# A change to a kernel

A Trainium2 kernel in raw Bass. Each change is traced through the code before it is run; then its result is given, and at the end why.

## The inputs

From the reference program:

~~~python
kernel_name = 'mk_cond_resid_d4_seqx_r8_c07b4d'
~~~

The reference program's inputs, by name, type and shape:

~~~text
x: float32 [32, 32, 256]
itok_B_1_198: int32 [32]
itok_B_0_6: int32 [32]
itok_Bx257_0_4111: int32 [32, 257]
itok_B_37_3939: int32 [32]
itok_B_0_15: int32 [32]
L0_cond_weights: float32 [200, 32, 32]
L1_cond_W: float32 [256, 256]
L1_cond_A: float32 [8, 16, 256]
L1_cond_Bm: float32 [8, 256, 16]
L1_cond_scalings: float32 [8]
L2_cond_Wq: float32 [256, 256]
L2_cond_Wk: float32 [128, 256]
L2_cond_Wv: float32 [128, 256]
L2_cond_Wo: float32 [256, 256]
L2_cond_q_norm_scale: float32 [32]
L2_cond_k_norm_scale: float32 [32]
L2_cond_k_blocks: float32 [4112, 4, 16, 32]
L2_cond_v_blocks: float32 [4112, 4, 16, 32]
L3_cond_W: float32 [16, 256, 256]
L3_cond_b: float32 [16, 256]
~~~

## The kernel

This version passes the check below. Parts that the changes do not touch are left out, as marked.

~~~python
from contextlib import ExitStack
import numpy as np
import concourse.bass as bass
from concourse import mybir
from concourse.alu_op_type import AluOpType as ALU
ACT = mybir.ActivationFunctionType
AX = mybir.AxisListType
F32 = mybir.dt.float32
BF16 = mybir.dt.bfloat16
I32 = mybir.dt.int32
P = 128
B, T, D = 32, 32, 256
KC = D // P
B4 = P // T
NT = B // B4
H, G, HD = 8, 4, 32
GS = H // G
KV = G * HD
BLOCK, WINDOW, NBLK = 16, 128, 257
SLOTS = 257
NPOOL = 16 * NBLK
SCALE = float(D) ** -0.5
EPS = 1e-6
THETA = 10000.0
ADAPTERS, RANK = 8, 16
EXPERTS = 16
NCOND = 200
KEYS = 160
KB = KEYS - P
WB = 11
WROWS = WB * BLOCK
SEQ_U = 11
UNITS = [(0, 11), (11, 11), (22, 10)]
NW = 3
NWI = B * NW
NEW0 = 0
WIN0 = NEW0 + B * T
NROWS = WIN0 + B * WROWS
BIG = 1e30
TURN, PV = 6, 7
KEEP_O, PROJECT, KEEP_X3, LAYER3, RESULT = (PV + i for i in (1, 1, 2, 2, 3))
TAIL = RESULT + 1
AHEAD = 10
TWO_PI_HI = 6.28125
TWO_PI_MID = 0.0019350051879882812
TWO_PI_LO = 2 * np.pi - TWO_PI_HI - TWO_PI_MID
ROUND = 12582912.0
PI_SAFE = 3.1415925
EARLY = ("unit_seq", "unit_blk", "unit_row", "wr_seq", "wr_blk", "wr_row", "in_tile", "quad", "inv")
LATE = ("ident",)
# ... lines 51 to 75 left out
        self.at, self.data, n = {}, [], 0
# ... lines 77 to 86 left out
def program(nc, x, cond, adapter_idx, table, kv_lens, expert_ids, W0, W1, A1, B1, s1, Wq, Wk, Wv, Wo, q_norm, k_norm,
# ... lines 88 to 90 left out
    def sb(name, shape, dt=F32):
        return ctx.enter_context(nc.sbuf_tensor(name, shape, dt))
    def sem(name):
        return ctx.enter_context(nc.semaphore(name))
    with ctx:
        mix_rows = nc.dram_tensor("mix_rows", [B * T, T], F32).ap()
        kv_rows = nc.dram_tensor("kv_rows", [NROWS, 2 * KV], F32).ap()
        cst = sb("cst", [P, cols.width])
        def C(name, parts=P, a=0, b=None):
            lo, hi = cols.at[name]
            return cst[0:parts, lo + a:(hi if b is None else lo + b)]
# ... lines 102 to 110 left out
        AT = sb("AT", [P, KC, P])
        BT = sb("BT", [P, D])
        xin = sb("xin", [P, NT, D])
# ... lines 114 to 129 left out
        warm = sb("warm", [P, 2])
        blk = sb("blk", [P, 3, BLOCK * KV])
        qsq, qcs, qsn = (blk[:, i, :].rearrange("p (n c) -> p n c", n=NT) for i in range(3))
        blkp = sb("blkp", [P, 2, BLOCK * KV])
        lens_i = sb("lens_i", [P, B + 1], I32)
        cond_i = sb("cond_i", [B, 1], I32)
# ... lines 136 to 148 left out
        diag = sb("diag", [P, 4, P])
        hit = sb("hit", [P, B * WB])
        later = sb("later", [P, NWI])
        wr = sb("wr", [P, 4, BLOCK])
        bits_i = sb("bits_i", [P, 4], I32)
        bits = sb("bits", [P, 4])
        rows = sb("rows", [B, 3, WROWS])
        rowA = sb("rowA", [P, B], I32)
        rowB = sb("rowB", [P, NT], I32)
        scal = sb("scal", [P, 1])
        amask = sb("amask", [P, B])
        pos = sb("pos", [P, NT])
        ang = sb("ang", [P, NT, 2, HD // 2])
        turns = sb("turns", [P, NT, 2, HD // 2])
        trig = sb("trig", [P, NT, 2, HD // 2])
        ns = sb("ns", [P, 2, 2, HD])
        rot = sb("rot", [P, 2, 2, NT, HD])
        hi = sb("hi", [P, B])
        sel8 = sb("sel8", [P, NT, B4])
        mask = sb("mask", [P, B, KEYS], BF16)
        kvA_own = sb("kvA", [P, B // 2, 2 * KV])
        over_blkp = blkp[:, :, :].rearrange("p i c -> p (i c)").rearrange("p (b c) -> p b c", c=2 * KV)
        kvA = lambda b, c: kvA_own[:, b, c] if b < B // 2 else over_blkp[:, b - B // 2, c]
        kvB_own = sb("kvB", [P, NT // 2, 2 * KV])
        VBD = xin[:, 0:4, :].rearrange("p n c -> p (n c)").rearrange("p (g b c) -> p g b c", g=2, b=B4)
        kvB = lambda g, c: kvB_own[:, g, c] if g < NT // 2 else xin[:, g, c]
        KT = sb("KT", [P, 2, B4, KEYS])
        QT = sb("QT", [P, NT, B4, GS * T])
        S = sb("S", [P, 2, 2, KEYS])
        pr = sb("pr", [P, 2, 2, B4, KEYS])
        prB = sb("prB", [P, 2, 2, B4, KB])
        nb = sb("nb", [P, 4, 2])
        rs = sb("rs", [P, 8, 2])
        ri = sb("ri", [P, 8, 2])
        PTA = sb("PTA", [P, 3, 2, P])
        PTB = sb("PTB", [P, 2, 2, P])
        oT = sb("oT", [P, 2, B4, GS, T])
        x3T = sb("x3T", [P, 2, KC, P])
        NE = 8
        We_own = sb("We", [P, NE // 2, KC, D])
        over_kvn = kvn[:, :, :].rearrange("p n c -> p (n c)").rearrange("p (e c o) -> p e c o", e=NE // 2, c=KC)
        We = lambda b: (We_own if b % NE < NE // 2 else over_kvn)[:, b % (NE // 2), :, :]
        be = sb("be", [P, 2, D])
        res = nat[:, :, 0, :]
        over_kvA = kvA_own[:, :, :].rearrange("p b c -> p (b c)").rearrange("p (i c) -> p i c", i=2)
        blk_src = [blk[:, 0, :], blk[:, 1, :], blk[:, 2, :], over_kvA[:, 0, :], over_kvA[:, 1, :],
                   kvn[:, :, :].rearrange("p n c -> p (n c)")]
        blk_dst = [blkp[:, 0, :], blkp[:, 1, :], QT[:, :, :, :].rearrange("p n b c -> p (n b c)"),
                   We_own[:, :, :, :].rearrange("p e c o -> p (e c o)"), blk[:, 2, :], over_kvA[:, 0, :]]
        bank = [ctx.enter_context(nc.psum_tensor(f"bank{i}", [P, 512], F32)) for i in range(8)]
        s_cst0 = sem("cst_early_loaded")
        s_cst, s_lens, s_cond, s_adp, s_ids, s_x = (sem(f"{n}_loaded") for n in ("cst", "lens", "cond", "adp", "ids", "x"))
        s_scal, s_norms, s_wo_l, s_wop = (sem(n) for n in ("scal_loaded", "norms_loaded", "wo_loaded", "wo_permuted"))
# ... lines 202 to 205 left out
        s_mixg, s_mixs, s_mixw = sem("mix_gathered"), sem("mix_in_scratch"), sem("mix_loaded")
        s_kn, s_ksin, s_qn, s_qsin, s_pb = (sem(n) for n in ("k_scaled", "k_sines_ready", "q_scaled", "q_sines_ready", "tail_probs_ready"))
        s_bl = [sem(f"blocks_loaded{i}") for i in range(6)]
        s_perm = [sem(f"blocks_permuted{i}") for i in range(6)]
        s_winw = [sem(f"window_written{i}") for i in range(6)]
        s_neww = sem("new_rows_written")
        s_diag, s_brd, s_inr, s_cnt, s_val, s_nrow, s_rowf, s_rowT, s_rowi = (
            sem(n) for n in ("diagonals_ready", "blocks_broadcast", "writers_ready", "overwrites_counted", "valid_ready",
                             "new_row_found", "key_rows_ready", "key_rows_turned", "key_rows_int"))
        s_wt, s_wtA, s_wtD = sem("weights_turned"), sem("weights_kept_act"), sem("weights_kept_dve")
        s_mix = sem("mix_ready")
        s_l0, s_x1A, s_x1D = sem("mix_done"), sem("x1_kept_act"), sem("x1_kept_dve")
        s_xa, s_xas, s_l1, s_x2 = sem("down_done"), sem("down_kept"), sem("layer1_done"), sem("x2_kept")
        s_am = sem("adapter_mask_ready")
        s_kvp, s_kvk, s_qp, s_qk = sem("kv_projected"), sem("kv_kept"), sem("q_projected"), sem("q_kept")
        s_an, s_tr, s_rt = sem("angles_ready"), sem("trig_ready"), sem("rotation_ready")
        s_ss, s_rt2, s_nstep, s_kready, s_qready = (
            sem(n) for n in ("sums_ready", "roots_ready", "norm_step", "k_ready", "q_ready"))
        s_hi, s_dist, s_mask = sem("middles_ready"), sem("distances_ready"), sem("masks_ready")
        dist = lambda g: pr[:, g % 2, g // 2 % 2, :, :]
        s_kvA = [sem(f"kvA_loaded{i}") for i in range(B)]
        s_kvB = [sem(f"kvB_loaded{i}") for i in range(NT)]
        s_kt, s_kta, s_ktb = sem("k_turned"), sem("kA_kept"), sem("kB_kept")
        s_qtr, s_qt = sem("q_turned"), sem("qT_kept")
        s_vbd = sem("v_diagonal_ready")
        s_sc, s_mx, s_exp, s_ri, s_pn = (sem(n) for n in (
            "scores_ready", "max_ready", "exp_ready", "inverse_ready", "probs_ready"))
        s_pt, s_pts, s_pv, s_ot = sem("probs_turned"), sem("probs_kept"), sem("pv_done"), sem("o_kept")
        s_wo, s_x3, s_l3, s_res = sem("wo_done"), sem("x3_kept"), sem("layer3_done"), sem("result_ready")
        s_we = [sem(f"expert_loaded{i}") for i in range(NE)]
        s_be = [sem(f"expert_bias_loaded{i}") for i in range(2)]
        s_out = [sem(f"output_written{i}") for i in range(2)]
        k_heads = lambda h: kvn[:, 4 * h:4 * h + 4, 0:KV].rearrange("p n (h e) -> p n h e", e=HD)
        q_heads = lambda h: qn[:, 4 * h:4 * h + 4, :].rearrange("p n (h e) -> p n h e", e=HD)
        of_half = lambda t, h: t[:, 4 * h:4 * h + 4, :].rearrange("p n (h e) -> p n h e", e=HD)
        k_sq, k_sin = (lambda h: of_half(ksq, h)), (lambda h: of_half(ksn, h))
        q_sq, q_cos, q_sin = (lambda h: of_half(qsq, h)), (lambda h: of_half(qcs, h)), (lambda h: of_half(qsn, h))
        table_of = lambda j, k, h, nh: rot[:, j, k, 4 * h:4 * h + 4, :].unsqueeze(2).broadcast_to([P, 4, nh, HD])
        turned = lambda m: m // B4 * (B4 + 1) + m % B4 + 2
        block = ctx.enter_context(nc.Block())
        pool_k = k_blocks.rearrange("n g o d -> n (g o d)")
        pool_v = v_blocks.rearrange("n g o d -> n (g o d)")
        LOADS = [(u, kv) for u in range(3) for kv in range(2)]
        def permutation(i):
            n = UNITS[LOADS[i][0]][1] * WB
            return (blk_src[i][0:n, :].rearrange("p (g o d) -> p g o d", g=G, o=BLOCK),
                    blk_dst[i][0:n, :].rearrange("p (o g d) -> p g o d", o=BLOCK, g=G))
        out_rows = out.rearrange("b t d -> (b t) d").rearrange("(n p) d -> n p d", p=P)
        @block.sync
        def _(sp):
            sp.dma_start(cond_i[:, :], cond.unsqueeze(1)).then_inc(s_cond, 16)
            sp.dma_start(lens_i[:, 0:B], kv_lens.partition_broadcast(P)).then_inc(s_lens, 16)
            sp.dma_start(cst[:, 0:cols.early], consts[:, 0:cols.early]).then_inc(s_cst0, 16)
            sp.dma_start(nat[:, :, 0, :], W1.rearrange("(c p) d -> p c d", p=P)).then_inc(s_w1, 16)
            for j in range(2):
                sp.dma_start(xin[:, 4 * j:4 * j + 4, :],
                             x.rearrange("b c t -> (b c) t").rearrange("(n p) t -> p n t", p=P)[:, 4 * j:4 * j + 4, :]) \
                    .then_inc(s_x, 16)
            sp.wait_ge(s_mixg, 16)
            sp.dma_start(mix_rows.rearrange("(b c) d -> b (c d)", c=T), mixg).then_inc(s_mixs, 16)
            sp.wait_ge(s_mixs, 16)
            sp.dma_start(mixw[:, :, :], mix_rows.rearrange("(n p) d -> p n d", p=P)).then_inc(s_mixw, 16)
            sp.dma_start(nat[:, 0, 2, :], Wk).then_inc(s_kvw, 16)
            sp.dma_start(nat[:, 1, 2, :], Wv).then_inc(s_kvw, 16)
            sp.dma_start(nat[:, :, 1, :], Wq.rearrange("(c p) d -> p c d", p=P)).then_inc(s_qw, 16)
            for i in (2, 0, 3, 4, 1, 5):
                u, kv = LOADS[i]
                b0, nb_ = UNITS[u]
                n = nb_ * WB
                sp.wait_ge(s_perm[i], 1)
                r0 = WIN0 + b0 * WROWS
                dst = kv_rows[r0:r0 + n * BLOCK, kv * KV:(kv + 1) * KV].rearrange("(p o) c -> p o c", o=BLOCK)
                sp.dma_start(dst, blk_dst[i][0:n, :].rearrange("p (o c) -> p o c", o=BLOCK)).then_inc(s_winw[i], 16)
            for h in range(2):
                sp.wait_ge(s_kready, h + 1)
                r0 = NEW0 + 4 * h * P
                sp.dma_start(kv_rows[r0:r0 + 4 * P, :].rearrange("(j p) c -> p j c", p=P),
                             kvn[:, 4 * h:4 * h + 4, :]).then_inc(s_neww, 16)
            sp.wait_ge(s_ids, 16)
            sp.wait_ge(s_winw[3], 16)
            def expert(b):
                g = b // B4
                if b >= NE:
                    sp.wait_ge(s_l3, (b - NE) // B4 + 1)
                if g >= 2 and b % B4 == 0:
                    sp.wait_ge(s_res, g - 1)
                if b == NE // 2:
                    sp.wait_ge(s_neww, 32)
                e = sp.value_load(ids_i[0:1, b:b + 1], min_val=0, max_val=EXPERTS - 1)
                sp.dma_start(We(b), W3[bass.ds(e, 1), :, :].rearrange("e (c p) o -> p (e c) o", p=P)) \
                    .then_inc(s_we[b % NE], 16)
                sp.dma_start(be[T * (b % B4):T * (b % B4) + T, g % 2, :],
                             b3[bass.ds(e, 1), :].rearrange("e o -> (e o)").partition_broadcast(T)).then_inc(s_be[g % 2], 16)
            for b in range(NE):
                expert(b)
            nxt = NE
            for g in range(NT):
                while nxt < B and (nxt - NE) // B4 <= g and not (nxt % B4 == 0 and nxt // B4 - 1 > g):
                    expert(nxt)
                    nxt += 1
                sp.wait_ge(s_res, g + 1)
                sp.dma_start(out_rows[g], res[:, g % 2, :]).then_inc(s_out[g % 2], 16)
            assert nxt == B
            for j in range(2):
                sp.wait_ge(s_out[j], 16 * NT // 2)
        @block.gpsimd
        def _(pool):
            pool.memset(ones[:, :], 1.0).then_inc(s_set, 1)
            pool.memset(lens_i[:, B:B + 1], 0).then_inc(s_set, 1)
            pool.memset(eps[:, :], EPS).then_inc(s_set, 1)
            pool.wait_ge(s_cond, 16)
            pool.indirect_dma_start(out=mixg, out_offset=None, in_=W0.rearrange("s c d -> s (c d)"),
                                    in_offset=bass.IndirectOffsetOnAxis(ap=cond_i[:, :], axis=0)).then_inc(s_mixg, 16)
            pool.wait_ge(s_tidx, 1)
            table_1 = table.rearrange("b s -> (b s)").unsqueeze(1)
            for u in range(4):
                n = UNITS[u][1] * WB if u < 3 else NWI
                pool.indirect_dma_start(out=tab_i[0:n, u:u + 1], out_offset=None, in_=table_1,
                                        in_offset=bass.IndirectOffsetOnAxis(ap=tidx_i[0:n, u:u + 1], axis=0)).then_inc(s_tab, 16)
            pool.wait_ge(s_wo_l, 16)
            for oc in range(KC):
                pool.tensor_copy(wo_s[:, oc, :].rearrange("p (s g d) -> p g s d", s=GS, g=G),
                                 nat[:, oc, 3, :].rearrange("p (g s d) -> p g s d", g=G, s=GS)).then_inc(s_wop, 1)
            pool.wait_ge(s_tab, 64)
            def load_blocks(i):
                u, kv = LOADS[i]
                n = UNITS[u][1] * WB
                pool.indirect_dma_start(out=blk_src[i][0:n, :], out_offset=None, in_=(pool_k, pool_v)[kv],
                                        in_offset=bass.IndirectOffsetOnAxis(ap=tab_i[0:n, u:u + 1], axis=0)).then_inc(s_bl[i], 16)
            for i in range(5):
                load_blocks(i)
            pool.wait_ge(s_mixs, 16)
            load_blocks(5)
            for i in (0, 1):
                src, dst = permutation(i)
                pool.wait_ge(s_bl[i], 16)
                pool.tensor_copy(dst, src).then_inc(s_perm[i], 1)
            for h in range(2):
                pool.wait_ge(s_kn, h + 1)
                pool.tensor_tensor(k_sin(h), k_heads(h), table_of(1, 1, h, G), ALU.mult).then_inc(s_ksin, 1)
            def gather_b(g):
                pool.indirect_dma_start(out=kvB(g, slice(0, 2 * KV)), out_offset=None, in_=kv_rows,
                                        in_offset=bass.IndirectOffsetOnAxis(ap=rowB[:, g:g + 1], axis=0)) \
                    .then_inc(s_kvB[g], 16)
            def gather_a(b):
                if b % B4 == 0:
                    gather_b(b // B4)
                pool.indirect_dma_start(out=kvA(b, slice(0, 2 * KV)), out_offset=None, in_=kv_rows,
                                        in_offset=bass.IndirectOffsetOnAxis(ap=rowA[:, b:b + 1], axis=0)).then_inc(s_kvA[b], 16)
            pool.wait_ge(s_l0, 4)
            pool.wait_ge(s_rowi, 5)
            for i in range(6):
                pool.wait_ge(s_winw[i], 16)
            pool.wait_ge(s_neww, 32)
            for b in range(AHEAD):
                gather_a(b)
            pool.wait_ge(s_cst0, 16)
            for n in range(B + 2):
                if n % B4 == 3 and n // B4 < NT:
                    g = n // B4
                    pool.wait_ge(s_kvB[g], 16)
                    if g >= 2:
                        pool.wait_ge(s_pv, B4 * (g - 1))
                    pool.tensor_tensor(VBD[:, g % 2, :, :],
                                       kvB(g, slice(KV, 2 * KV)).unsqueeze(1).broadcast_to([P, B4, KV]),
                                       C("quad").unsqueeze(2).broadcast_to([P, B4, KV]), ALU.mult).then_inc(s_vbd, 1)
                if n >= 2:
                    k = n - 2
                    pool.wait_ge(s_ri, k + 1)
                    pool.tensor_tensor(prB[:, k // B4 % 2, :, k % B4, :], pr[:, k // B4 % 2, :, k % B4, P:KEYS],
                                       ri[:, k % 8, :].unsqueeze(2).broadcast_to([P, 2, KB]), ALU.mult).then_inc(s_pb, 1)
                if n + AHEAD < B:
                    gather_a(n + AHEAD)
        @block.scalar
        def _(act):
            act.dma_start(cst[:, cols.early:], consts[:, cols.early:]).then_inc(s_cst, 16)
            act.dma_start(natA[:, :], A1.rearrange("n r d -> (n r) d")).then_inc(s_ab, 16)
            for oc in range(KC):
                act.dma_start(natB[:, oc, :].rearrange("p (n r) -> p n r", r=RANK),
                              B1[:, oc * P:(oc + 1) * P, :].rearrange("n o r -> o n r")).then_inc(s_ab, 16)
            act.dma_start(adp_i[:, :], adapter_idx.partition_broadcast(P)).then_inc(s_adp, 16)
            act.dma_start(scal[:, :], s1.unsqueeze(1).broadcast_to([ADAPTERS, RANK])).then_inc(s_scal, 16)
            for j, w in enumerate((q_norm, k_norm)):
                act.dma_start(ns[:, j, 0, :], w.partition_broadcast(P)).then_inc(s_norms, 16)
            act.dma_start(ids_i[:, :], expert_ids.unsqueeze(0)).then_inc(s_ids, 16)
            act.dma_start(nat[:, :, 3, :], Wo.rearrange("(c p) d -> p c d", p=P)).then_inc(s_wo_l, 16)
            def keep_weights(nth, src, dst):
                act.wait_ge(s_wt, nth)
                act.copy(dst[:, :, :], bank[src][:, :].rearrange("p (c o) -> p c o", c=2)).then_inc(s_wtA, 1)
            keep_weights(1, 0, W1T)
            for h in range(2):
                act.wait_ge(s_l0, 2 * h + 1)
                act.copy(x1T[:, 0, 512 * h:512 * h + 512], bank[(5, 0)[h]][:, :]).then_inc(s_x1A, 1)
            keep_weights(3, 4, WoT)
            for i in (2, 3):
                src, dst = permutation(i)
                act.wait_ge(s_bl[i], 16)
                act.copy(dst, src).then_inc(s_perm[i], 1)
            keep_weights(4, 2, WkvT)
            def distances(g):
                if g == 0:
                    act.wait_ge(s_hi, 1)
                if g >= 4:
                    act.wait_ge(s_mask, g - 3)
                for j in range(B4):
                    act.activation(dist(g)[:, j, :], C("iota"), ACT.Square, bias=hi[:, B4 * g + j:B4 * g + j + 1]) \
                        .then_inc(s_dist, 1)
# ... lines 413 to 415 left out
            act.activation(warm[:, 0:1], eps[:, 0:1], ACT.Sqrt)
            act.wait_ge(s_cst0, 16)
            act.wait_ge(s_cst, 16)
            distances(0)
            distances(1)
            act.wait_ge(s_perm[5], 1)
            for t in range(NT // 2):
                act.wait_ge(s_kvp, t + 1)
                b_ = bank[1 + t][:, :].rearrange("p (j c) -> p j c", j=2)
                act.copy(kvn[:, 2 * t:2 * t + 2, :], b_).then_inc(s_kvk, 1)
                act.activation(ksq[:, 2 * t:2 * t + 2, :], b_[:, :, 0:KV], ACT.Square).then_inc(s_kvk, 1)
                if t % 2:
                    h = t // 2
                    act.wait_ge(s_ss, h + 1)
                    act.activation(rstdk[:, 4 * h:4 * h + 4, :], ssk[:, 4 * h:4 * h + 4, :], ACT.Sqrt,
                                   bias=eps[:, 0:1], scale=1.0 / HD).then_inc(s_rt2, 1)
                    distances(2 + h)
            act.wait_ge(s_perm[0], 1)
            act.wait_ge(s_perm[1], 1)
            act.wait_ge(s_winw[4], 16)
            for t in range(NT // 2):
# ... lines 437 to 440 left out
                if t % 2:
# ... lines 442 to 446 left out
                    act.activation(rstd[:, 4 * h:4 * h + 4, :], ssq[:, 4 * h:4 * h + 4, :], ACT.Sqrt,
                                   bias=eps[:, 0:1], scale=1.0 / HD).then_inc(s_rt2, 1)
                    if h == 0:
                        distances(4)
                        distances(5)
            act.activation(warm[:, 1:2], eps[:, 0:1], ACT.Exp)
            def keep_q(h):
                for i in range(2):
                    act.wait_ge(s_qtr, 2 * h + i + 1)
                    if h == 0 and i == 0:
                        act.wait_ge(s_winw[2], 16)
                    for j in range(2):
                        act.copy(QT[:, 4 * h + 2 * i + j, :, :].rearrange("p b (s t) -> p s b t", s=GS),
                                 bank[((5, 6), (0, 7))[h][i]][:, j * D:j * D + D].rearrange("p (s b t) -> p s b t", s=GS, b=B4)) \
                            .then_inc(s_qt, 1)
            def keep_kb(g):
                act.wait_ge(s_kt, 2 * g + 2)
                if g >= 2:
                    act.wait_ge(s_sc, 2 * B4 * (g - 1))
                act.copy(KT[:, g % 2, :, P:KEYS], bank[1][:, 0:P].rearrange("p (b r) -> p b r", b=B4)).then_inc(s_ktb, 1)
            def keep_probs(seq):
                g, j = divmod(seq, B4 + 1)
                act.wait_ge(s_pt, seq + 1)
                if j == 0:
                    if g >= 2:
                        act.wait_ge(s_pv, B4 * (g - 1))
                    dst = PTB[:, g % 2, :, :]
                else:
                    m = B4 * g + j - 1
                    if m >= 3:
                        act.wait_ge(s_pv, m - 2)
                    dst = PTA[:, m % 3, :, :]
                act.copy(dst, bank[5 + seq % 2][:, 0:2 * P].rearrange("p (u r) -> p u r", u=2)).then_inc(s_pts, 1)
# ... lines 480 to 482 left out
            for n in range(B + TURN):
                if n < B:
                    act.wait_ge(s_mx, 2 * n + 2)
                    if n >= 2 * B4:
                        m = n - 2 * B4
                        act.wait_ge(s_pt, turned(m))
                        act.wait_ge(s_pb, m + 1)
                    for u in range(2):
                        act.activation(pr[:, n // B4 % 2, u, n % B4, :], S[:, n % 2, u, :], ACT.Exp,
# ... lines 492 to 501 left out
        def _(dve):
            ix = [0]
            def step(ins):
                ix[0] += 1
                ins.then_inc(s_ix, 1)
                dve.wait_ge(s_ix, ix[0])
# ... lines 508 to 517 left out
            step(cp(slot[:, :, :], slot_i[:, :, :]))
            dve.wait_ge(s_cst0, 16)
            step(tt(sel[:, 0:3, 0:SEQ_U], slot[:, 0, :].rearrange("p (u b) -> p u b", b=SEQ_U),
                    C("unit_seq").unsqueeze(1).broadcast_to([P, 3, SEQ_U]), ALU.mult))
# ... lines 522 to 529 left out
            step(tt(hi[:, :], lens[:, 0:B], first[:, 0:B], ALU.subtract))
            ts(hi[:, :], hi[:, :], -1.0, (WINDOW - 1) / 2, ALU.mult, ALU.add).then_inc(s_ix, 1)
            ix[0] += 1
            dve.wait_ge(s_ix, ix[0])
# ... lines 534 to 538 left out
            for k in range(2):
                tt(ang[:, :, k, :], pos[:, :].unsqueeze(2).broadcast_to([P, NT, HD // 2]),
                   C("inv").unsqueeze(1).broadcast_to([P, NT, HD // 2]), ALU.mult).then_inc(s_ix, 1)
            ix[0] += 2
            dve.wait_ge(s_ix, ix[0])
# ... lines 544 to 553 left out
            def masks(g):
                dve.wait_ge(s_dist, B4 * (g + 1))
                ts(mask[:, B4 * g:B4 * g + B4, :], dist(g), (WINDOW / 2) ** 2, -BIG, ALU.is_ge, ALU.mult).then_inc(s_mask, 1)
            dve.wait_ge(s_wt, 2)
            cp(AT[:, :, :], bank[1][:, 0:D].rearrange("p (c o) -> p c o", c=KC)).then_inc(s_wtD, 1)
            cp(BT[:, :], bank[1][:, D:2 * D]).then_inc(s_wtD, 1)
            for h in range(2):
# ... lines 561 to 563 left out
                for t in range(4 * h, 4 * h + 4):
                    tt(mix[:, t, :].rearrange("p (q d) -> p q d", q=B4),
                       mixw[:, t, :].unsqueeze(1).broadcast_to([P, B4, T]),
                       C("quad").unsqueeze(2).broadcast_to([P, B4, T]), ALU.mult).then_inc(s_ix, 1)
                ix[0] += 4
                dve.wait_ge(s_ix, ix[0])
                tt(mix[:, n4, :], mix[:, n4, :], ident.unsqueeze(1).broadcast_to([P, 4, P]), ALU.add).then_inc(s_mix, 1)
            dve.wait_ge(s_adp, 16)
            dve.wait_ge(s_scal, 16)
            step(cp(amask[:, :], adp_i[:, :]))
            ts(amask[:, :], amask[:, :], C("adapter"), scal[:, 0:1], ALU.is_equal, ALU.mult).then_inc(s_am, 1)
            def scale_down(h):
                dve.wait_ge(s_xa, h + 1)
                tt(xaT[:, 512 * h:512 * h + 512].rearrange("p (b t) -> p b t", t=T),
                   bank[2 + h][:, :].rearrange("p (b t) -> p b t", t=T),
                   amask[:, 16 * h:16 * h + 16].unsqueeze(2).broadcast_to([P, 16, T]), ALU.mult).then_inc(s_xas, 1)
            def residual(k):
                oc, h = k % 2, k // 2
                dve.wait_ge(s_l1, k + 1)
                if k == 0:
                    dve.wait_ge(s_x1A, 2)
                    dve.wait_ge(s_x1D, 2)
                tt(x2T[:, oc, 512 * h:512 * h + 512], bank[(4, 5, 6, 0)[k]][:, :],
                   x1T[:, oc, 512 * h:512 * h + 512], ALU.add).then_inc(s_x2, 1)
            def permute(i, source_of):
                src, dst = permutation(i)
                dve.wait_ge(s_bl[i], 16)
                dve.wait_ge(s_perm[source_of], 1)
                cp(dst, src).then_inc(s_perm[i], 1)
# ... lines 593 to 598 left out
            for u in range(4):
                n = UNITS[u][1] * WB if u < 3 else NWI
                ts(diag[0:n, u, 0:n], C("ident", n, 0, n), tab[0:n, u:u + 1], None, ALU.mult).then_inc(s_diag, 1)
            for h in range(2):
                dve.wait_ge(s_l0, 2 * h + 2)
# ... lines 604 to 611 left out
            stt(later[0:NWI, :], bank[7][0:NWI, B * WB:B * WB + NWI], tab[0:NWI, 3:4], C("later", NWI),
                ALU.is_equal, ALU.mult).then_inc(s_inr, 1)
            ts(hit[0:NWI, :], bank[7][0:NWI, 0:B * WB], tab[0:NWI, 3:4], None, ALU.is_equal).then_inc(s_inr, 1)
            dve.wait_ge(s_am, 1)
            scale_down(0)
            dve.wait_ge(s_cnt, 1)
            step(stt(wr[0:NWI, 1, :], bank[7][0:NWI, 448:448 + BLOCK], 0.0, wr[0:NWI, 2, :], ALU.is_equal, ALU.mult))
            tt(wr[0:NWI, 3, :], wr[0:NWI, 1, :], wr[0:NWI, 0, :], ALU.mult).then_inc(s_val, 1)
            scale_down(1)
            step(tt(sel[0:B, 1, 0:B], slot[0:B, 1, 0:B], C("ident", B, 0, B), ALU.mult))
# ... lines 622 to 629 left out
            for k in (1, 2, 3):
                ts(bits[0:B, k:k + 1], bits[0:B, k:k + 1], 1.0 / (1 << k), None, ALU.mult).then_inc(s_ix, 1)
            ix[0] += 3
            dve.wait_ge(s_ix, ix[0])
# ... lines 634 to 637 left out
            for kc in range(KC):
                cp(WqT[:, kc, :, :].rearrange("p s (g d) -> p s g d", g=G),
                   bank[3][:, kc * D:(kc + 1) * D].rearrange("p (g s d) -> p s g d", g=G, s=GS)).then_inc(s_wtD, 1)
            dve.wait_ge(s_nrow, 1)
            step(stt(rows[:, 0, :], bank[7][0:B, 0:WROWS], 0.0, C("win_row", B), ALU.is_equal, ALU.mult))
# ... lines 643 to 658 left out
            for j in range(2):
                for k in range(2):
                    for hf in range(2):
                        e = slice(HD // 2 * hf, HD // 2 * hf + HD // 2)
                        tt(rot[:, j, k, :, e], trig[:, :, 1 - k, :],
                           ns[:, j, k, e].unsqueeze(1).broadcast_to([P, NT, HD // 2]), ALU.mult).then_inc(s_rt, 1)
            dve.wait_ge(s_rt, 8)
            nstep = [0]
            def nlink(ins):
                nstep[0] += 1
                ins.then_inc(s_nstep, 1)
                dve.wait_ge(s_nstep, nstep[0])
            def norm_rotate(j, h, nh, heads, sq, cosp, sinp, ss, rr, kept, scaled, sin_done, done):
                def sums():
                    dve.wait_ge(s_kvk if j else s_qk, kept)
                    dve.tensor_reduce(ss[:, 4 * h:4 * h + 4, :], sq, AX.X, ALU.add).then_inc(s_ss, 1)
                def scale():
                    dve.wait_ge(s_rt2, h + 1 if j else h + 3)
                    nlink(dve.reciprocal(rr[:, 4 * h:4 * h + 4, :], rr[:, 4 * h:4 * h + 4, :]))
                    tt(heads, heads, rr[:, 4 * h:4 * h + 4, :].unsqueeze(3).broadcast_to([P, 4, nh, HD]), ALU.mult).then_inc(scaled, 1)
                def cosines():
                    dve.wait_ge(scaled, h + 1)
                    nlink(tt(cosp, heads, table_of(j, 0, h, nh), ALU.mult))
                def sines():
                    if j == 0:
                        tt(sinp, heads, table_of(0, 1, h, nh), ALU.mult).then_inc(sin_done, 1)
                def add_halves():
                    e0, e1 = slice(0, HD // 2), slice(HD // 2, HD)
                    dve.wait_ge(sin_done, h + 1)
                    tt(heads[:, :, :, e0], cosp[:, :, :, e0], sinp[:, :, :, e1], ALU.add).then_inc(s_nstep, 1)
                    tt(heads[:, :, :, e1], cosp[:, :, :, e1], sinp[:, :, :, e0], ALU.add).then_inc(s_nstep, 1)
                    nstep[0] += 2
                    dve.wait_ge(s_nstep, nstep[0])
                    dve.sem_inc(done, 1)
# ... lines 693 to 697 left out
            SUMS, BY_ROOT, COS, SIN, ADD = range(5)
# ... lines 699 to 704 left out
            for q in range(B4):
                ts(rowB[T * q:T * q + T, :], bank[7][0:KB, 240:240 + B].rearrange("p (n b) -> p n b", b=B4)[:, :, q],
                   1.0, None, ALU.subtract).then_inc(s_rowi, 1)
            k_part[0][ADD]()
# ... lines 709 to 718 left out
            q_part[0][COS]()
            q_part[0][SIN]()
            q_part[0][ADD]()
            q_part[1][SUMS]()
            for g in range(NT // 2, NT):
                masks(g)
            def keep_k(g):
                dve.wait_ge(s_kt, 2 * g + 1)
                if g >= 2:
                    dve.wait_ge(s_sc, 2 * B4 * (g - 1))
                cp(KT[:, g % 2, :, 0:P], bank[1][:, :].rearrange("p (b r) -> p b r", b=B4)).then_inc(s_kta, 1)
            q_part[1][BY_ROOT]()
            q_part[1][COS]()
            q_part[1][SIN]()
            q_part[1][ADD]()
            keep_k(0)
            dve.wait_ge(s_mask, NT)
            def normalise(n):
                dve.wait_ge(s_exp, 2 * n + 2)
                dve.reciprocal(ri[:, n % 8, :], rs[:, n % 8, :]).then_inc(s_ri, 1)
                dve.wait_ge(s_ri, n + 1)
                for u in range(2):
                    e_ = pr[:, n // B4 % 2, u, n % B4, 0:P]
                    ts(e_, e_, ri[:, n % 8, u:u + 1], None, ALU.mult).then_inc(s_pn, 1)
            for n in range(B + TAIL):
                if n < B:
                    if n >= 2:
                        dve.wait_ge(s_exp, 2 * n - 2)
                    for u in range(2):
                        dve.wait_ge(s_sc, 2 * n + u + 1)
                        dve.tensor_tensor_reduce(S[:, n % 2, u, :], bank[2 + (2 * n + u) % 3][:, 0:KEYS], mask[:, n, :],
                                                 -SCALE, 3e38, ALU.add, ALU.min, nb[:, n % 4, u:u + 1]).then_inc(s_mx, 1)
                k = n - KEEP_O
                if 0 <= k < B and k % B4 == B4 - 1:
                    g = k // B4
                    dve.wait_ge(s_pv, k + 1)
                    if g >= 2:
                        dve.wait_ge(s_wo, g - 1)
                    cp(oT[:, g % 2, :, :, :].rearrange("p b s t -> p b (s t)"),
                       bank[0][:, 0:D].rearrange("p (b c) -> p b c", b=B4)).then_inc(s_ot, 1)
                if 2 <= n < B + 2:
                    normalise(n - 2)
                if n % B4 == 0 and n // B4 + 1 < NT:
                    keep_k(n // B4 + 1)
                k = n - KEEP_X3
                if 0 <= k < B and k % B4 == B4 - 1:
                    g = k // B4
                    dve.wait_ge(s_wo, g + 1)
                    if g >= 2:
                        dve.wait_ge(s_l3, g - 1)
                    tt(x3T[:, g % 2, :, :], bank[7][:, 0:D].rearrange("p (c r) -> p c r", c=KC),
                       x2T[:, :, g * P:(g + 1) * P], ALU.add).then_inc(s_x3, 1)
                k = n - RESULT
                if 0 <= k < B and k % B4 == B4 - 1:
                    g = k // B4
                    dve.wait_ge(s_l3, g + 1)
                    dve.wait_ge(s_be[g % 2], 16 * B4 * (g // 2 + 1))
                    if g >= 2:
                        dve.wait_ge(s_out[g % 2], 16 * (g // 2))
                    tt(res[:, g % 2, :], bank[7][:, D:2 * D], be[:, g % 2, :], ALU.add).then_inc(s_res, 1)
        @block.tensor
        def _(pe):
            mm, tr = pe.matmul, pe.transpose
            pe.wait_ge(s_cst, 16)
            def turn_square(j, src, m, waits):
                for s, v in waits:
                    pe.wait_ge(s, v)
                for kc in range(KC):
                    for oc in range(KC):
                        c0 = kc * D + oc * P
                        i_ = tr(bank[j][:, c0:c0 + P], src[:, oc, m, kc * P:(kc + 1) * P], ident)
                i_.then_inc(s_wt, 1)
# ... lines 791 to 797 left out
            for h in range(2):
                pe.wait_ge(s_mix, h + 1)
                pe.wait_ge(s_x, 16 * (h + 1)) if h == 0 else pe.wait_ge(s_x, 32)
                if h == 0:
                    pe.wait_ge(s_x, 32)
# ... lines 803 to 817 left out
            def down(h):
                pe.wait_ge(s_x1A, h + 1)
                pe.wait_ge(s_x1D, h + 1)
                for kc in range(KC):
                    i_ = mm(bank[2 + h][:, :], AT[:, kc, :], x1T[:, kc, 512 * h:512 * h + 512], start=(kc == 0), stop=(kc == KC - 1))
                i_.then_inc(s_xa, 1)
# ... lines 824 to 832 left out
            pe.wait_ge(s_inr, 2)
            mm(bank[7][0:NWI, 448:448 + BLOCK], later[0:NWI, :], wr[0:NWI, 2, :], start=True, stop=True).then_inc(s_cnt, 1)
            def layer1(k):
                oc, h = k % 2, k // 2
                o = bank[(4, 5, 6, 0)[k]]
                for kc in range(KC):
                    mm(o[:, :], W1T[:, kc, oc * P:(oc + 1) * P], x1T[:, kc, 512 * h:512 * h + 512], start=(kc == 0), stop=False)
                pe.wait_ge(s_xas, h + 1)
                mm(o[:, :], BT[:, oc * P:(oc + 1) * P], xaT[:, 512 * h:512 * h + 512], start=False, stop=True).then_inc(s_l1, 1)
            def project_kv(h):
                pe.wait_ge(s_x2, 2 * (h + 1))
                pe.wait_ge(s_xas, 2)
                for t in range(4 * h, 4 * h + 4):
                    for kc in range(KC):
                        i_ = mm(bank[1 + t // 2][:, (t % 2) * D:(t % 2) * D + D], x2T[:, kc, t * P:(t + 1) * P], WkvT[:, kc, :],
                                start=(kc == 0), stop=(kc == KC - 1))
                    if t % 2:
                        i_.then_inc(s_kvp, 1)
# ... lines 851 to 866 left out
            tr(bank[7][:, 200:200 + B], rows[:, 1, 0:P], ident[0:B, 0:B])
            tr(bank[7][0:KB, 240:240 + B], rows[:, 1, P:KEYS], ident[0:B, 0:B]).then_inc(s_rowT, 1)
            layer1(3)
            project_kv(1)
# ... lines 871 to 880 left out
            def turn_q(h):
                pe.wait_ge(s_qready, h + 1)
                for i in range(2):
                    for j in range(2):
                        for c in range(GS):
                            i_ = tr(bank[((5, 6), (0, 7))[h][i]][:, j * D + c * P:j * D + c * P + P],
                                    qn[:, 4 * h + 2 * i + j, c * KV:(c + 1) * KV], ident)
                    i_.then_inc(s_qtr, 1)
            def turn_ka(g):
                if g >= 1:
                    pe.wait_ge(s_ktb, g)
                else:
                    pe.wait_ge(s_kvk, NT)
                for j in range(B4):
                    b = B4 * g + j
                    pe.wait_ge(s_kvA[b], 16)
                    i_ = tr(bank[1][:, j * P:(j + 1) * P], kvA(b, slice(0, KV)), ident)
                i_.then_inc(s_kt, 1)
            def turn_kb(g):
                pe.wait_ge(s_kta, g + 1)
                pe.wait_ge(s_kvB[g], 16)
                tr(bank[1][:, 0:P], kvB(g, slice(0, KV)), ident).then_inc(s_kt, 1)
            def scores(n):
                g, j = divmod(n, B4)
# ... lines 905 to 908 left out
                for u in range(2):
# ... lines 910 to 912 left out
                    for k in range(2):
                        h = slice(HD * (2 * u + k), HD * (2 * u + k) + HD)
                        i_ = mm(bank[2 + i % 3][GS * T * k:GS * T * k + GS * T, 0:KEYS], QT[h, g, j, :], KT[h, g % 2, j, :],
                                start=True, stop=True)
                    i_.then_inc(s_sc, 1)
            def turn_probs(seq):
                g, j = divmod(seq, B4 + 1)
                if j == 0:
                    pe.wait_ge(s_pb, B4 * (g + 1))
                else:
                    pe.wait_ge(s_pn, 2 * (B4 * g + j))
                if seq >= 2:
                    pe.wait_ge(s_pts, seq - 1)
                else:
                    pe.wait_ge(s_qt, NT // 2)
                for u in range(2):
                    src = prB[:, g % 2, u, :, :].rearrange("p b r -> p (b r)") if j == 0 else pr[:, g % 2, u, j - 1, 0:P]
                    i_ = tr(bank[5 + seq % 2][:, u * P:(u + 1) * P], src, ident)
                i_.then_inc(s_pt, 1)
            def pv(n):
                g, j = divmod(n, B4)
                pe.wait_ge(s_pts, g * (B4 + 1) + j + 2)
                if j == 0:
                    if g:
                        pe.wait_ge(s_ot, g)
                    else:
                        pe.wait_ge(s_qt, NT)
                pe.wait_ge(s_vbd, g + 1)
                for k in range(G):
                    o = bank[0][HD * k:HD * k + HD, j * GS * T:(j + 1) * GS * T]
                    c = slice(GS * T * (k % 2), GS * T * (k % 2) + GS * T)
                    v = slice(KV + HD * k, KV + HD * k + HD)
                    mm(o, kvA(n, v), PTA[:, n % 3, k // 2, c], start=True, stop=False)
                    i_ = mm(o, VBD[:, g % 2, j, HD * k:HD * k + HD], PTB[:, g % 2, k // 2, c], start=False, stop=True)
                i_.then_inc(s_pv, 1)
            def project(g):
                pe.wait_ge(s_ot, g + 1)
                if g:
                    pe.wait_ge(s_res, g)
                else:
                    pe.wait_ge(s_qt, NT)
                for oc in range(KC):
                    for s in range(GS):
                        i_ = mm(bank[7][:, oc * P:(oc + 1) * P], WoT[:, s, oc * P:(oc + 1) * P], oT[:, g % 2, :, s, :],
                                start=(s == 0), stop=(s == GS - 1))
                i_.then_inc(s_wo, 1)
            def layer3(g):
                pe.wait_ge(s_x3, g + 1)
                o = bank[7][:, D:2 * D]
                for kc in range(KC):
                    mm(o[:, kc * P:(kc + 1) * P], x3T[:, g % 2, kc, :], ident, start=(kc == 0), stop=False, skip_group_check=True)
                for j in range(B4):
                    b = B4 * g + j
                    pe.wait_ge(s_we[b % NE], 16 * (b // NE + 1))
                    for kc in range(KC):
                        i_ = mm(o[T * j:T * j + T, :], x3T[:, g % 2, kc, T * j:T * j + T], We(b)[:, kc, :],
                                start=False, stop=(kc == KC - 1), skip_group_check=True)
                i_.then_inc(s_l3, 1)
            for h in range(2):
# ... lines 972 to 975 left out
            for n in range(B + TAIL):
                if n + 1 < B:
                    scores(n + 1)
                if n % B4 == 0 and n // B4 + 1 < NT:
                    turn_ka(n // B4 + 1)
                if n % B4 == 1 and n // B4 + 1 < NT:
                    turn_kb(n // B4 + 1)
                m = n - TURN
# ... lines 984 to 989 left out
                k = n - PROJECT
                if 0 <= k < B and k % B4 == B4 - 1:
                    project(k // B4)
                k = n - LAYER3
                if 0 <= k < B and k % B4 == B4 - 1:
                    layer3(k // B4)
_INS = ["x", "itok_B_1_198", "itok_B_0_6", "itok_Bx257_0_4111", "itok_B_37_3939", "itok_B_0_15", "L0_cond_weights",
# ... lines 997 to 999 left out
def kernel(**inputs):
# ... lines 1001 to 1004 left out
    for name in _INS:
        a = np.ascontiguousarray(inputs[name])
        arrays[f"in_{name}"] = a
        args.append(nc.dram_tensor(f"in_{name}", a.shape, mybir.dt.from_np(a.dtype), kind="ExternalInput").ap())
    c = Columns().data
    arrays["in_consts"] = c
    args.append(nc.dram_tensor("in_consts", c.shape, F32, kind="ExternalInput").ap())
    args.append(nc.dram_tensor("out", (B, T, D), F32, kind="ExternalOutput").ap())
# ... lines 1013 to 1016 left out
~~~

## The check

Each version is built for the chip and then run in the instruction-level simulator with its race detector on. The run must end, and the outputs must be finite and agree with the reference within bounds. A version can fail by a data race, a semaphore race, a deadlock, NaN or inf, wrong values, a read of memory that it has not written, or a refusal by the build. The simulator fills memory that was never written with NaN and refuses most reads of bytes that still belong to an earlier tile.

## Change 1, to the kernel above

~~~diff
--- before.py
+++ after.py
@@ -170,8 +170,7 @@
         over_blkp = blkp[:, :, :].rearrange("p i c -> p (i c)").rearrange("p (b c) -> p b c", c=2 * KV)
         kvA = lambda b, c: kvA_own[:, b, c] if b < B // 2 else over_blkp[:, b - B // 2, c]
         kvB_own = sb("kvB", [P, NT // 2, 2 * KV])
-        VBD = xin[:, 0:4, :].rearrange("p n c -> p (n c)").rearrange("p (g b c) -> p g b c", g=2, b=B4)
-        kvB = lambda g, c: kvB_own[:, g, c] if g < NT // 2 else xin[:, g, c]
+        kvB = lambda g, c, r=slice(0, P): kvB_own[r, g, c] if g < NT // 2 else xin[r, g, c]
         KT = sb("KT", [P, 2, B4, KEYS])
         QT = sb("QT", [P, NT, B4, GS * T])
         S = sb("S", [P, 2, 2, KEYS])
@@ -227,7 +226,6 @@
         s_kvB = [sem(f"kvB_loaded{i}") for i in range(NT)]
         s_kt, s_kta, s_ktb = sem("k_turned"), sem("kA_kept"), sem("kB_kept")
         s_qtr, s_qt = sem("q_turned"), sem("qT_kept")
-        s_vbd = sem("v_diagonal_ready")
         s_sc, s_mx, s_exp, s_ri, s_pn = (sem(n) for n in (
             "scores_ready", "max_ready", "exp_ready", "inverse_ready", "probs_ready"))
         s_pt, s_pts, s_pv, s_ot = sem("probs_turned"), sem("probs_kept"), sem("pv_done"), sem("o_kept")
@@ -283,6 +281,8 @@
                              kvn[:, 4 * h:4 * h + 4, :]).then_inc(s_neww, 16)
             sp.wait_ge(s_ids, 16)
             sp.wait_ge(s_winw[3], 16)
+            for b in range(AHEAD):
+                sp.wait_ge(s_kvA[b], 16)
             def expert(b):
                 g = b // B4
                 if b >= NE:
@@ -357,25 +357,8 @@
             for i in range(6):
                 pool.wait_ge(s_winw[i], 16)
             pool.wait_ge(s_neww, 32)
-            for b in range(AHEAD):
+            for b in range(B):
                 gather_a(b)
-            pool.wait_ge(s_cst0, 16)
-            for n in range(B + 2):
-                if n % B4 == 3 and n // B4 < NT:
-                    g = n // B4
-                    pool.wait_ge(s_kvB[g], 16)
-                    if g >= 2:
-                        pool.wait_ge(s_pv, B4 * (g - 1))
-                    pool.tensor_tensor(VBD[:, g % 2, :, :],
-                                       kvB(g, slice(KV, 2 * KV)).unsqueeze(1).broadcast_to([P, B4, KV]),
-                                       C("quad").unsqueeze(2).broadcast_to([P, B4, KV]), ALU.mult).then_inc(s_vbd, 1)
-                if n >= 2:
-                    k = n - 2
-                    pool.wait_ge(s_ri, k + 1)
-                    pool.tensor_tensor(prB[:, k // B4 % 2, :, k % B4, :], pr[:, k // B4 % 2, :, k % B4, P:KEYS],
-                                       ri[:, k % 8, :].unsqueeze(2).broadcast_to([P, 2, KB]), ALU.mult).then_inc(s_pb, 1)
-                if n + AHEAD < B:
-                    gather_a(n + AHEAD)
         @block.scalar
         def _(act):
             act.dma_start(cst[:, cols.early:], consts[:, cols.early:]).then_inc(s_cst, 16)
@@ -740,6 +723,10 @@
                 for u in range(2):
                     e_ = pr[:, n // B4 % 2, u, n % B4, 0:P]
                     ts(e_, e_, ri[:, n % 8, u:u + 1], None, ALU.mult).then_inc(s_pn, 1)
+                if n >= 2 * B4:
+                    dve.wait_ge(s_pt, n // B4 * (B4 + 1) - 2 * B4 - 1)
+                tt(prB[:, n // B4 % 2, :, n % B4, :], pr[:, n // B4 % 2, :, n % B4, P:KEYS],
+                   ri[:, n % 8, :].unsqueeze(2).broadcast_to([P, 2, KB]), ALU.mult).then_inc(s_pb, 1)
             for n in range(B + TAIL):
                 if n < B:
                     if n >= 2:
@@ -937,13 +924,13 @@
                         pe.wait_ge(s_ot, g)
                     else:
                         pe.wait_ge(s_qt, NT)
-                pe.wait_ge(s_vbd, g + 1)
                 for k in range(G):
                     o = bank[0][HD * k:HD * k + HD, j * GS * T:(j + 1) * GS * T]
                     c = slice(GS * T * (k % 2), GS * T * (k % 2) + GS * T)
                     v = slice(KV + HD * k, KV + HD * k + HD)
+                    r = slice(T * j, T * j + T)
                     mm(o, kvA(n, v), PTA[:, n % 3, k // 2, c], start=True, stop=False)
-                    i_ = mm(o, VBD[:, g % 2, j, HD * k:HD * k + HD], PTB[:, g % 2, k // 2, c], start=False, stop=True)
+                    i_ = mm(o, kvB(g, v, r), PTB[r, g % 2, k // 2, c], start=False, stop=True)
                 i_.then_inc(s_pv, 1)
             def project(g):
                 pe.wait_ge(s_ot, g + 1)
~~~

### Trace

**1. The hunks.**
- Views: `VBD` (over `xin[:, 0:4]`) goes, and `kvB` gains a partition slice `r`.
- Semaphores: `s_vbd` goes.
- sync: ten waits on `s_kvA[0..9]` are added before the expert loads.
- gpsimd: all 32 `gather_a` (and with them 8 `gather_b`) run back to back. The `s_cst0` wait, the `VBD` products and the `prB` products go, with waits on `s_kvB`, `s_pv` and `s_ri`.
- vector: `normalise` now writes `prB`, increments `s_pb`, and waits on `s_pt` from n = 8.
- tensor: `pv` loses the `s_vbd` wait. Its second matmul contracts the 32 partitions `r` of `kvB` and `PTB` into bank 0.

**2. Is the K = 32 product the same sum?** `VBD[:, g%2, j, :]` was `kvB` values times `quad`, indexed by j, and used against all 128 rows of `PTB`. `rowB[T * q:T * q + T, :]` puts sequence q's tail keys on partitions 32q..32q+31. `prB` is turned from `"p b r -> p (b r)"` with KB = 160 − 128 = 32, so `PTB` row 32b + r holds sequence b's key r. For n = 5 (g = 1, j = 1), `r` = 32..63 on both operands. For n = 31, j = 3 and `r` = 96..127. The rows dropped are those of other sequences, which the mask removed. `v` = 128 + 32k still selects V. The value is kept.

**3. Operand legality.** Both operands of the new matmul start at 0, 32, 64 or 96. The output starts at HD·k, also one of those. The Trainium skill's TensorE page allows tile (32i, 32j), taking row from the operands' start and column from the output's start. The shapes are [32, 32] and [32, 64] into [32, 64], matching `o`. `scores` already has contractions of 32 partitions starting as high as 96 (`HD * (2 * u + k)`, u = k = 1). `xin[r, g, c]` spans 256 columns per g, as 2·KV needs. Legal.

**4. Accumulation in bank 0.** For each k, the K = 128 matmul has `start=True`, and the K = 32 one has `start=False` on the same `o`, immediately next. The clear covers bank 0 × quadrant k, and then the second adds on set bits. Does the clear for j = 1 damage j = 0? That group is already complete, and only bits are cleared. Could row tiles collide? The PSUM page warns of different row tiles writing one bank × quadrant at once. The K = 128 tile uses every row group, row group j included, so it is not a disjoint row tile that could run beside the next one. Between the K = 32 matmuls of j and j + 1 in one quadrant stand full-row matmuls. Matmuls start and complete in program order, per the same page. No fault here.

**5. What orders `kvB` and `PTB` for `pv` without `s_vbd`?** `turn_kb(g)` executes `pe.wait_ge(s_kvB[g], 16)` on the same queue, for g + 1 at iteration 4g + 1. Keys for g must be turned before `scores` of g, and `pv` lags them. `PTB`: `pe.wait_ge(s_pts, g * (B4 + 1) + j + 2)` is at least 5g + 2, past seq 5g, which wrote it. `PTB` reuse in `keep_probs` waits `s_pv` at 4(g − 1), unchanged. Closed.

**6. `prB` on the vector engine.** Inputs: `dve.wait_ge(s_exp, 2 * n + 2)` covers `pr` tails and `dve.wait_ge(s_ri, n + 1)` covers `ri`, both inside `normalise` before the product. The in-place scaling touches columns 0:128, the product reads 128:160, so neighbours are disjoint. Shapes are [P, 2, 32] throughout.

Reuse of `prB[g % 2]`: reader is `turn_probs` with j = 0, seq 5g. For n = 8 the wait is 2·5 − 9 = 1, meaning seq 0 done. For n = 12 it is 15 − 9 = 6, seq 5 done. For n = 31 it is 35 − 9 = 26, seq 25 (group 5) done. Exact in each case.

`pr` tail reuse: ScalarE waits `s_pb` at m + 1 with m = n − 8, now met by the vector engine's n − 8 product. `ri[n % 8]` is rewritten after `s_exp` of n, which follows that wait; so its earlier reader is done. `s_pb` still has one incrementing engine.

**7. Can these waits lock up?** `normalise(8)` needs `s_pt` ≥ 1, but ScalarE's exp 8 already waited for `turned(0)` = 2, so it holds by then. `turn_probs(0)` needs `s_pb` = 4, from `normalise(3)` at vector iteration 5. That iteration needs scores up to 5, issued by tensor iteration 4; with TURN = 6 the turning index starts at tensor iteration 6. Middle: group 3's turn needs `s_pb` = 16, from `normalise(15)` at vector iteration 17. The last `oT` copy before it is at iteration 15 (k = 7), needing `s_pv` = 8, whose probabilities are earlier groups'. Last: `normalise(31)` is at iteration 33, before the late `oT` copy. The lines placing `turn_probs` and `pv`, and part of `scores`, are left out; the printed waits show no cycle.

**8. Early gathers.** Each b and g has its own slot, so no recycling was lost.
- `kvA(16..31)` lies on `blkp`, the destination of permutations 0 and 1; the six `s_winw` waits precede the gathers.
- `kvA(0..15)` covers `over_kvA`, source of 3 and 4 and destination of 5; the same waits cover it.
- `kvB(4..7)` is `xin[:, 4:8]`, whose readers are the layer 0 matmuls; `pool.wait_ge(s_l0, 4)` stands before.
- Does a late q computation use `blkp`? `qsq, qcs, qsn` are views of `blk`, not `blkp`.
- Indices: `s_rowi` ≥ 5 is unchanged. Table rows: `s_neww` = 32 and the `s_winw` waits complete.
- Pool no longer reads `cst` here, so the dropped `s_cst0` wait guards nothing.

**9. The new sync waits.** `s_kvA[0..9]` need Pool, which needs `s_winw[0..5]` and `s_neww`. All those DMAs are issued on sync above these waits. `s_rowi` comes from vector code before the main loop, which has no printed wait on experts. No cycle; experts merely start later. Each `s_kvA[b]` still gets one increment of 16.

**10. Weighing.** The riskiest new access is the vector write of `prB` against TensorE's transpose; `dve.wait_ge(s_pt, n // B4 * (B4 + 1) - 2 * B4 - 1)` closes it. Next is the direct `kvB` read, closed by `s_kvB[g]` in `turn_kb`. A small residue is the mixed row-tile accumulation and the left-out lines. The forecast is a pass.

Verdict before the run: it passes the check (chance of passing: 86 in 100).

### Result

The version failed with a data race.

~~~text
PsumBankConflict: PSUM bank conflict (core 0): PE WRITE(bank0) and the earlier PE WRITE(bank0) both use PSUM bank 0, partitions 0-31, and nothing orders them: the earlier instruction is PE instruction #177 and engine PE is only synchronized with PE instructions through #175. PSUM collision: two Tensor Engine matmuls from different row tiles (stationary operands at SBUF partitions 0 and 32, tiling mode 32x32) write the same PSUM bank quadrant (partitions 0-31 and 0-31) without ordering. The PE array runs different row tiles of one tiling mode concurrently; on trn2 this is NRT error 1004 (PSUM_COLLISION) at 4 or more fp32 columns per matmul and silently wrong sums at 1-2 columns.
Prior Instruction I-2356 :  PE Matmult out=[dt.float32@bank0_set:[[512, 32], [1, 64]]] in=[dt.float32@PTB_set:[[512, 32], [1, 64]], dt.float32@kvB_set+128:[[1024, 32], [1, 32]]] start_tensor_calc=False stop_tensor_calc=True tile_size=(32, 32) tile_position=(0, 0) 
Current Instruction I-2384 :  PE Matmult out=[dt.float32@bank0_set+64:[[512, 32], [1, 64]]] in=[dt.float32@PTB_set+16384:[[512, 32], [1, 64]], dt.float32@kvB_set+32896:[[1024, 32], [1, 32]]] start_tensor_calc=False stop_tensor_calc=True tile_size=(32, 32) tile_position=(32, 0) 
~~~

## Trying a fix

Both writers in the message are the new K = 32 matmul of `pv`, at k = 0. I-2356 has tile_position (0, 0) and `bank0` offset 0: g = 0, j = 0. I-2384 has (32, 0), offset 64, `PTB` offset 32·512 = 16384 and `kvB` offset 32·1024 + 128 = 32896: j = 1. The earlier write is PE instruction #177; PE is synchronized only through #175. Changing `r` with j made different row tiles write quadrant 0. The K = 128 matmul between them waits for nothing, so queue order alone remains, which does not order row tiles. Every k and next j repeats this. A repair can make `pv(n)` wait for `pv(n-1)`, whose last matmul raises `s_pv` to n. At j = 0, g ≥ 1, `s_ot` already supplies this. Within one `pv`, `r` is constant and quadrants differ.

~~~diff
--- before.py
+++ after.py
@@ -925,4 +925,6 @@
                     else:
                         pe.wait_ge(s_qt, NT)
+                else:
+                    pe.wait_ge(s_pv, n)
                 for k in range(G):
                     o = bank[0][HD * k:HD * k + HD, j * GS * T:(j + 1) * GS * T]
~~~

Before `pv(n)` with j ≥ 1, `s_pv` ≥ n means the last matmul of `pv(n-1)` is complete, and matmuls complete in program order, so all four quadrants are free of the other row tile. The n increments stand earlier on the same queue, so no cycle arises. What remains is a second fault behind the first: the 40 gathers issued together, or the K = 128 and K = 32 writes in one quadrant. Neither shows a printed fault, so a pass is likely. Chance of passing: 85 in 100.

The patched version passed the check.

The run confirms that `pe.wait_ge(s_pv, n)` cures the fault in the simulator; it was not run on a chip. The K = 32 form stays. The wait also holds the K = 128 matmuls, for which the message asks no such order, until `pv(n - 1)` is complete. That `pv` is called once for each n in rising order rests on left-out lines; the count n in the wait depends on it. "Waits for nothing" is too strong: `pe.wait_ge(s_pts, g * (B4 + 1) + j + 2)` precedes `pv(1)`, but its count does not cover `pv(0)`. No other printed place needs mending.

## Why change 1 failed

The rule is on the PSUM page and in the message: different row tiles of one tiling mode may not write one bank × quadrant at the same time, and software has to supply the order. Before the change `VBD[:, g % 2, j, ...]` contracted all 128 partitions, so there was one row tile.

The 64 columns written exceed the four from which error 1004 was measured. Full-row matmuls stand between this pair, however, and whether the chip would still overlap them is not settled here.

The trace in hindsight. Step 4 went wrong. It asked "Could row tiles collide?" and answered that "Between the K = 32 matmuls of j and j + 1 in one quadrant stand full-row matmuls" and that matmuls start and complete in program order. It took an intervening full-row matmul as ordering the pair, and in-order start and completion as excluding overlap. The TensorE page shows row tiles starting about 4 ns apart and running together, while still completing in order. For j = 1 to 3 `pv` had no wait that covers the preceding `pv`: its `s_pts` wait reaches back, through `keep_probs`, only to `pv(n - 2)`, and the `s_ot` wait stands only at j = 0.

Step 3 used `scores` as a precedent for legality only. There the output `bank[2 + i % 3][GS * T * k:GS * T * k + GS * T, 0:KEYS]` puts the two row tiles of one `u` in different quadrants; `pv` puts four row tiles in the same one.

Step 10 ranked this as "a small residue" below the `prB` write. Steps 2 and 6, on the value of the K = 32 product and on the reuse of `prB`, hold, and the patched version keeps those parts.

To carry over. When a matmul's contraction is cut to a slice of the partitions that moves with a loop index, list bank, quadrant and row tile for each trip. Two different row tiles of one mode must not write one bank × quadrant at the same time. The check asks for an order by completion between them even when full-row matmuls stand in between on the queue; a wait on the earlier matmul's semaphore gives it, and so does a chain through another engine, as with `s_ot`.
